# A change to a kernel

A Trainium2 kernel in raw Bass for eight cores. Each change is traced through the code before it is run; then its result is given, and at the end why.

## The inputs

From the reference program:

~~~python
kernel_name = 'mk_seq_postln_d1_jaxref_1024_54949a'
def setup_inputs(seed: int = 0):
    np.random.seed(seed)
    _w = jnp.asarray
    def _L0_attn_setup():
        import jax, jax.numpy as jnp
        import numpy as np
        DT = 1.0
        N_HEAD = 16
        key = jax.random.key(seed)
        ks = jax.random.split(key, 10)
        B, T, D = (2, 2048, 1024)
        s = 1.0 / np.sqrt(D)
        return {'x': jax.random.normal(ks[0], (B, T, D), dtype=jnp.float32), 'Wq': jax.random.uniform(ks[1], (D, D), jnp.float32, -s, s), 'bq': jnp.zeros((D,), jnp.float32), 'Wk': jax.random.uniform(ks[2], (D, D), jnp.float32, -s, s), 'bk': jnp.zeros((D,), jnp.float32), 'Wv': jax.random.uniform(ks[3], (D, D), jnp.float32, -s, s), 'bv': jnp.zeros((D,), jnp.float32), 'Wo': jax.random.uniform(ks[4], (D, D), jnp.float32, -s, s), 'bo': jnp.zeros((D,), jnp.float32), 'alpha': jnp.float32(0.01)}
    _L0_attn_in = _L0_attn_setup()
    def _L0_ffn_setup():
        import jax, jax.numpy as jnp
        import numpy as np
        BLOCK = 16
        _GRID = jnp.array([0.0, 0.5, 1.0, 1.5, 2.0, 3.0, 4.0, 6.0], dtype=jnp.float32)
        _MID = jnp.array([0.25, 0.75, 1.25, 1.75, 2.5, 3.5, 5.0], dtype=jnp.float32)
        def fp4_quant_dequant(x):
            shape = x.shape
            xb = x.reshape(shape[:-1] + (shape[-1] // BLOCK, BLOCK))
            scale = jnp.max(jnp.abs(xb), axis=-1, keepdims=True) / 6.0
            scale = jnp.maximum(scale, jnp.float32(1e-12))
            xn = xb / scale
            idx = jnp.searchsorted(_MID, jnp.abs(xn))
            q = _GRID[idx] * jnp.sign(xn) * scale
            return q.reshape(shape)
        def fp4_linear(x, w):
            xq = fp4_quant_dequant(x)
            wq = fp4_quant_dequant(w)
            return jnp.einsum('bsk,nk->bsn', xq, wq)
        key = jax.random.key(seed)
        k1, k2, k3, k4 = jax.random.split(key, 4)
        H, I = (1024, 2816)
        x = jax.random.normal(k1, (4, 4096, H), dtype=jnp.float32)
        w_gate = jax.random.normal(k2, (I, H), dtype=jnp.float32) * 0.02
        w_up = jax.random.normal(k3, (I, H), dtype=jnp.float32) * 0.02
        w_down = jax.random.normal(k4, (H, I), dtype=jnp.float32) * 0.02
        return {'x': x, 'w_gate': w_gate, 'w_up': w_up, 'w_down': w_down}
    _L0_ffn_in = _L0_ffn_setup()
    _d = {
        "L0_attn_x": _L0_attn_in["x"],
        "L0_attn_Wq": _L0_attn_in["Wq"],
        "L0_attn_bq": _L0_attn_in["bq"],
        "L0_attn_Wk": _L0_attn_in["Wk"],
        "L0_attn_bk": _L0_attn_in["bk"],
        "L0_attn_Wv": _L0_attn_in["Wv"],
        "L0_attn_bv": _L0_attn_in["bv"],
        "L0_attn_Wo": _L0_attn_in["Wo"],
        "L0_attn_bo": _L0_attn_in["bo"],
        "L0_attn_alpha": _L0_attn_in["alpha"],
        "L0_ffn_w_gate": _L0_ffn_in["w_gate"],
        "L0_ffn_w_up": _L0_ffn_in["w_up"],
        "L0_ffn_w_down": _L0_ffn_in["w_down"],
    }
    _x0 = _d["L0_attn_x"]
    _d["L0_attn_x"] = jax.random.normal(jax.random.fold_in(jax.random.key(seed), 1), (8, 2048, 1024), dtype=_x0.dtype)
    del _x0
    return _d
~~~

## The kernel

This version passes the check below. Parts that the changes do not touch are left out, as marked.

~~~python
import numpy as np
import concourse.bass as bass
import concourse.mybir as mybir
from concourse.bass_utils import run_bass_kernel_spmd
from contextlib import ExitStack
F32 = mybir.dt.float32
BF16 = mybir.dt.bfloat16
U16 = mybir.dt.uint16
AF = mybir.ActivationFunctionType
ALU = mybir.AluOpType
AX = mybir.AxisListType
T = 2048
D = 1024
NP = 8
NTT = T // 128
NCT = D // 128
QC = 512
NQC = T // QC
I_FF = 2816
HF = I_FF // 2
NIT = I_FF // 128
EPS = 1e-5
S_MUL = 2.0 ** 63 / 6.0
S_MIN = 1e-12 * 2.0 ** 63
X_MUL = (1.0 - 2.0 ** -24) * 2.0 ** -63
Q_MUL = 2.0 ** 63
class Sem:
    def __init__(self, nc, es, name):
        self.h = es.enter_context(nc.semaphore(name))
        self.n = 0
class Tok:
    def __init__(self, sem, at, seq):
        self.sem = sem
        self.at = at
        self.seq = seq
        self.val = None
class Prog:
    ENGS = ("tensor", "vector", "scalar", "gpsimd", "sync")
    def __init__(self):
        self.ops = {e: [] for e in self.ENGS}
        self.own = {}
        self.seq = 0
    def op(self, eng, at, fn, waits=(), sem=None, k=1, signal=True):
        self.seq += 1
        if sem is None and signal:
            sem = self.own[eng]
        tok = Tok(sem, at, self.seq) if sem is not None else None
        waits = [t for t in waits if t is not None]
        for t in waits:
            assert (t.at, t.seq) < (at, self.seq), (eng, t.at, at)
        self.ops[eng].append((at, self.seq, fn, waits, sem, k, tok))
        return tok
    def finish(self):
        for eng in self.ENGS:
            self.ops[eng].sort(key=lambda o: (o[0], o[1]))
            for (_, _, _, _, sem, k, tok) in self.ops[eng]:
                if sem is not None:
                    sem.n += k
                    tok.val = sem.n
    def emit(self, eng, e):
        done = {}
        for (_, _, fn, waits, sem, k, _) in self.ops[eng]:
            need = {}
            for t in waits:
                if t.val > need.get(t.sem, (0,))[0]:
                    need[t.sem] = (t.val, t.sem.h)
            for s, (v, h) in need.items():
                if v > done.get(s, 0):
                    e.wait_ge(h, v)
                    done[s] = v
            i = fn(e)
            if sem is not None:
                i.then_inc(sem.h, k)
def build_program():
    nc = bass.Bass("TRN2", target_bir_lowering=False)
    dram = lambda n, s, dt=F32, kind="ExternalInput": nc.dram_tensor(n, s, dt, kind=kind).ap()
# ... lines 77 to 101 left out
    with es:
        for e, n in (("tensor", "sT"), ("vector", "sV"), ("scalar", "sA"), ("gpsimd", "sG")):
            p.own[e] = Sem(nc, es, n)
        sem = lambda n: Sem(nc, es, n)
        sems = lambda n, k: [Sem(nc, es, f"{n}{i}") for i in range(k)]
        BASE = 16384
        KB = 1024
        def sb(name, cols, dt, off):
            size = cols * (4 if dt == F32 else 2)
            assert off % 32 == 0 and BASE + off + size <= 229344, (name, off, size)
            return nc.alloc_sbuf_tensor_at(name, [128, cols], dt, offset=BASE + off).ap()
        O_C = 0
        O_X = 17 * KB
        O_AT = O_X + 32 * KB
        O_R1 = O_AT + 32 * KB
        O_R2 = O_R1 + 44 * KB
        O_EV = O_R2 + 48 * KB
        O_QZ = O_EV + 10 * KB
        bqs = sb("bqs", NCT, F32, O_C)
        bq8 = sb("bq8", NCT, F32, O_C + 32)
        bks = sb("bks", NCT, F32, O_C + 64)
        aneg = sb("aneg", 1, F32, O_C + 96)
        nhalf = sb("nhalf", 1, F32, O_C + 128)
        stat = sb("stat", 64, F32, O_C + 384)
        one33 = sb("one33", 128, BF16, O_C + 640)
        bo33 = sb("bo33", D, BF16, O_C + 1 * KB)
        bvb = sb("bvb", D, F32, O_C + 5 * KB)
        tab = sb("tab", 1944, F32, O_C + 9 * KB)
        xT = sb("xTs", NCT * T, BF16, O_X).rearrange("p (q c t) -> p q c t", q=NQC, t=QC)
        attnT = sb("attnT", NP * T, BF16, O_AT).rearrange("p (c t) -> p c t", t=T)
        wqk = [[sb(f"wqk{s}{w}", NCT * 128, BF16, O_R1 + (2 * s + w) * 2 * KB)
                .rearrange("p (c m) -> p c m", m=128) for w in range(2)] for s in range(2)]
        wvs = sb("wvs", NCT * 512, BF16, O_R1 + 8 * KB).rearrange("p (c m) -> p c m", m=512)
        VW = NTT * 4 * 144
        Vt = [sb("V0", VW, BF16, O_R1 + 16 * KB), sb("V1", VW, BF16, O_R2)]
        VV = [v.rearrange("p (k n d) -> p k n d", n=4, d=144) for v in Vt]
        KT = [sb("KT0", T, BF16, O_R1 + 34 * KB), sb("KT1", T, BF16, O_R2 + 18 * KB)]
        QR = [[sb(f"Q{i}{n}", QC, BF16, o + n * KB) for n in range(4)]
              for i, o in enumerate((O_R2 + 22 * KB, O_R2 + 26 * KB, O_R1 + 38 * KB))]
        PTR = 5
        PT = [sb(f"PT{i}", 2 * QC, BF16, O_R2 + (30 + 2 * i) * KB) for i in range(PTR)]
        SD = [sb(f"SD{i}", 2 * QC, F32, O_R2 + (40 + 4 * i) * KB) for i in range(2)]
        AVs = [[sb(f"AV{h}{i}", QC, F32, O_EV + (4 * i + 2 * h) * KB) for h in range(2)]
               for i in range(2)]
        recD = sb("recD", QC, F32, O_EV + 8 * KB)
        cD = sb("cD", 8, F32, O_C + 192)
        cR = sb("cR", 8, F32, O_C + 224)
        wst = [sb(f"wst{i}", HF, F32, O_QZ + 5632 * i) for i in range(2)]
        wqo = [sb(f"wqo{i}", HF, BF16, O_QZ + 11264 + 2816 * i) for i in range(2)]
        wtr = [sb(f"wtr{i}", HF, BF16, O_QZ + 16896 + 2816 * i) for i in range(2)]
        qr = sb("qr", 88, F32, O_QZ + 22528)
        qs = sb("qs", 88, F32, O_QZ + 22880)
        ring = [sb(f"ring{i}", D, F32, O_X + 4 * KB * i) for i in range(4)]
        wo = sb("wos", NCT * D, BF16, O_X + 16 * KB).rearrange("p (c d) -> p c d", d=D)
        wdT = sb("wdT", NIT * D, BF16, O_X + 20 * KB).rearrange(
            "p (q i d) -> p q i d", i=NIT, d=128)
        wgT = sb("wgT", NIT * D, BF16, O_R1).rearrange("p (n c i) -> p n c i", c=NCT, i=128)
        wuT = sb("wuT", NIT * D, BF16, O_R1 + 44 * KB).rearrange(
            "p (n c i) -> p n c i", c=NCT, i=128)
        O_Z = O_R1 + 88 * KB
        x1qT = [sb(f"x1qT{i}", D, BF16, O_Z + 2 * KB * i).rearrange(
            "p (c t) -> p c t", t=128) for i in range(2)]
        hb = [sb(f"hb{i}", HF, F32, O_Z + 4 * KB + 5632 * i) for i in range(3)]
        hq = [sb(f"hq{i}", HF, BF16, O_Z + 20992 + 2816 * i) for i in range(2)]
        hqT = [sb(f"hqT{i}", I_FF, BF16, O_Z + 26624 + 5632 * i).rearrange(
            "p (i t) -> p i t", t=128) for i in range(2)]
        wrow = [sb(f"wrow{i}", D, F32, O_QZ + 4 * KB * i) for i in range(5)] + ring
        W_SLOT = [5, 6, 7, 8] + [(0, 1, 2, 3, 4, 5)[k % 6] for k in range(NTT - 4)]
        assert O_QZ == O_Z + 14 * KB
        stat2 = sb("stat2", 64, F32, O_C + 3 * KB)
        sg = [sb(f"sg{i}", QC, F32, O_C + 5 * KB + 2 * KB * i) for i in range(2)]
        x1q = [sb(f"x1q{i}", D, BF16, O_C + 9 * KB + 2 * KB * i) for i in range(2)]
        junk = sb("junk", D, BF16, O_C + 13 * KB)
        fr = sb("fr", 88, F32, O_C + 15 * KB)
        fs = sb("fs", 88, F32, O_C + 15 * KB + 384)
        ps = es.enter_context(nc.psum_tensor("ps", [128, 4096], F32)).ap()
        sc_ps = [ps[:, 1024 * i:1024 * (i + 1)] for i in range(3)]
        ps_ab = [ps[:, 3072:3584], ps[:, 3584:4096]]
# ... lines 180 to 182 left out
        TE, DV, AC, PO, SP = "tensor", "vector", "scalar", "gpsimd", "sync"
        op = p.op
        def quant_chain(src, xn, o, F, r, s):
# ... lines 186 to 192 left out
            return [
                (1.22 * k, lambda e: e.tensor_reduce(
                    out=r, in_=blk(src), axis=AX.X, op=ALU.max, apply_absolute_value=True)),
                (0.22, lambda e: e.tensor_scalar(
                    out=s, in0=r, scalar1=S_MUL, scalar2=S_MIN, op0=ALU.mult, op1=ALU.max)),
                (0.56 * k, lambda e: e.reciprocal(out=r, in_=s)),
                (1.23 * k, lambda e: e.scalar_tensor_tensor(
                    out=blk(xn), in0=blk(src), scalar=X_MUL, in1=bc(r),
                    op0=ALU.mult, op1=ALU.mult)),
                (0.69 * k, lambda e: e.tensor_scalar(
                    out=u, in0=hi, scalar1=32.0, scalar2=None, op0=ALU.add)),
                (0.43 * k, lambda e: e.tensor_scalar(
                    out=u, in0=u, scalar1=0xFFC0, scalar2=None, op0=ALU.bitwise_and)),
                (1.23 * k, lambda e: e.scalar_tensor_tensor(
                    out=blk(o), in0=blk(o), scalar=Q_MUL, in1=bc(s),
                    op0=ALU.mult, op1=ALU.mult)),
            ]
        d_x = sems("dX", 4)
# ... lines 211 to 213 left out
        def load_x(c, a):
            t_x[c] = op(PO, a, lambda e: e.dma_start(
                out=xT[:, c], in_=xT_h[c].rearrange("p (c t) -> p c t", t=QC)),
                sem=d_x[c], k=16)
        def load_qk(hp, a, free):
            s = hp % 2
            for w, h in ((0, wq_h), (1, wk_h)):
                t_w[hp] = op(PO, a, lambda e, w=w, h=h: e.dma_start(
                    out=wqk[s][w], in_=h[hp].rearrange("p (c m) -> p c m", m=128)),
                    [free], sem=d_w[s], k=16)
        def load_v(g, a, free):
            t_v[g] = op(PO, a, lambda e: e.dma_start(
                out=wvs, in_=wv_h[g].rearrange("p (c m) -> p c m", m=512)),
                [free], sem=d_v, k=16)
        load_qk(0, -104, None)
        load_x(0, -103)
        load_v(0, -102, None)
        load_x(1, -101)
        load_x(2, -100)
        load_x(3, -99)
        load_qk(1, -98, None)
        d_c = sem("dC")
        for dst, src in ((bqs, bq_h), (bks, bk_h), (aneg, al_h)):
            t_c = op(SP, -100, lambda e, dst=dst, src=src: e.dma_start(out=dst, in_=src),
                     sem=d_c, k=16)
        bof = sb("bof", D, F32, O_R2 + 40 * KB)
        boh = sb("boh", D, F32, O_R2 + 44 * KB)
        d_b = sem("dB")
        t_b = op(SP, -96, lambda e: e.dma_start(out=bvb, in_=bv_h), [t_x[0]], sem=d_b, k=16)
        d_o = sem("dO")
        for r0 in (0, 32):
            t_o = op(SP, -96, lambda e, r0=r0: e.dma_start(
                out=bof[r0:r0 + 1, :], in_=bo_h), [t_x[0]], sem=d_o, k=16)
        iota = lambda c0, pat, base, cm: op(
            PO, -97, lambda e: e.iota(out=tab[:, c0[0]:c0[1]], pattern=pat, base=base,
                                      channel_multiplier=cm,
                                      allow_small_or_imprecise_dtypes=True))
        iota((0, 384), [[1, 384]], -128, -1)
        iota((384, 896), [[1, 512]], 0, 0)
        iota((896, 1408), [[-1, 512]], 511, 0)
        iota((1408, 1664), [[-1, 256]], 255, 0)
        iota((1664, 1920), [[1, 256]], 0, 0)
        iota((1920, 1932), [[128, 12]], 128, -1)
        op(PO, -97, lambda e: e.memset(nhalf, -0.5))
        t_i = iota((1932, 1944), [[128, 12]], 1, 1)
        for v in Vt:
            t_one = op(DV, -95.5, lambda e, v=v: e.memset(
                v.rearrange("p (k d) -> p k d", d=72)[:, :, 64:72], 1.0))
        op(DV, -95.5, lambda e: e.memset(one33, 1.0))
        op(DV, -95.5, lambda e: e.tensor_scalar(
            out=bq8, in0=bqs, scalar1=0.125, scalar2=None, op0=ALU.mult), [t_c])
        t1 = op(DV, -95.5, lambda e: e.tensor_scalar(
            out=aneg, in0=aneg, scalar1=-1.0, scalar2=None, op0=ALU.mult), [t_c])
        t2 = op(DV, -95.5, lambda e: e.scalar_tensor_tensor(
            out=tab, in0=tab, scalar=-1.0, in1=tab, op0=ALU.mult, op1=ALU.max), [t_i])
        t3 = op(AC, -95, lambda e: e.activation(
            out=tab, in_=tab, func=AF.Exp, scale=aneg[:, 0:1]), [t1, t2])
        t_tab = op(DV, -94, lambda e: e.tensor_scalar(
            out=tab[:, 384:1920], in0=tab[:, 384:1920], scalar1=0.125, scalar2=None,
            op0=ALU.mult), [t3])
        toep = tab[:, 0:384]
        strB = tab[:, 384:896]
        strA = tab[:, 896:1408]
        strM = tab[:, 1408:1920]
        sclB = tab[:, 1920:1932]
        sclA = tab[:, 1932:1944]
        b0 = op(DV, -94.0, lambda e: e.memset(bo33[0:64, :], 0.0))
        b1 = op(DV, -93.8, lambda e: e.tensor_copy(out=bo33[0:1, :], in_=bof[0:1, :]),
                [b0, t_o])
        b2 = op(DV, -93.7, lambda e: e.tensor_copy(out=bo33[32:33, :], in_=bof[32:33, :]),
                [b1])
        b3 = op(DV, -93.6, lambda e: e.tensor_copy(out=boh[32:33, :], in_=bo33[32:33, :]), [b2])
        t_bo = op(DV, -93.5, lambda e: e.tensor_tensor(
            out=bo33[32:33, :], in0=bof[32:33, :], in1=boh[32:33, :], op=ALU.subtract), [b3])
        units = [(hp, qc) for hp in range(NP) for qc in range(NQC)]
        NU = len(units)
        def at(u, j):
            return 16 * u + j
# ... lines 292 to 297 left out
        BUF = [(j - (j > 7)) % 2 for j in range(16)]
        durs = []
        def dv(a, dur, fn, waits):
            durs.append((a, dur))
            return op(DV, a, fn, waits)
# ... lines 303 to 308 left out
        first_jobs.append(("Q", 0, 2))
        jobs = {u: [] for u in range(NU)}
        jobs[0] = [("K", 1, 0), ("K", 1, 1)]
        jobs[1] = [("Q", 0, 3), ("K", 1, 2)]
        jobs[2] = [("Q", 1, 0), ("K", 1, 3)]
        jobs[3] = [("Q", 1, 1)]
        vj = [("V", 1, t) for t in range(NTT)]
        for u in range(NU - 2):
            if u < 16:
                jobs[u] += vj[:1]
# ... lines 319 to 328 left out
        PB, DB = 4, 5
# ... lines 330 to 339 left out
        def put_proj(job, keys, bi=PB):
# ... lines 341 to 351 left out
            for i in range(NCT):
# ... lines 353 to 362 left out
                last = i == NCT - 1
                tok = op(TE, kk, fn, ft + need if i == 0 else [], signal=last)
            ke = kk + 0.1
            if kind == "V":
                f = dv(ke, 0.69, lambda e: e.tensor_tensor(
                    out=VV[g][:, tt].rearrange("p n (h d) -> p n h d", d=72)[:, :, :, 0:64],
                    in0=pt.rearrange("p (n h d) -> p n h d", n=4, h=2),
                    in1=bvb[:, g * 512:(g + 1) * 512].rearrange("p (n h d) -> p n h d", n=4, h=2),
                    op=ALU.add), [tok, t_b])
                v_tok[(g, tt)] = f
            elif kind == "K":
                f = dv(ke, 0.75, lambda e: e.tensor_scalar(
                    out=KT[hp % 2][:, c * 512:(c + 1) * 512], in0=pt,
                    scalar1=bks[:, hp:hp + 1], scalar2=None, op0=ALU.add),
                    [tok, t_c, slot_last.get(hp - 2)])
                k_tok[(hp, c)] = f
            else:
                if bi == PB:
                    ke += 2.2
                qs_ = QR[(4 * hp + c) % 3]
                old = q_last.get(4 * hp + c - 3)
                f = op(AC, ke, lambda e: e.activation(
                    out=qs_[0], in_=pt, func=AF.Identity,
                    bias=bq8[:, hp:hp + 1], scale=0.125), [tok, t_tab, old])
                q_tok[(hp, c, 0)] = f
                for n, ok, st in ((3, True, strM), (1, c > 0, strB), (2, c < 3, strA)):
                    if ok:
                        ke += 0.05
                        f = dv(ke, 0.75, lambda e, n=n, st=st: e.scalar_tensor_tensor(
                            out=qs_[n], in0=pt, scalar=bqs[:, hp:hp + 1], in1=st,
                            op0=ALU.add, op1=ALU.mult), [f, old])
                        q_tok[(hp, c, n)] = f
            bfree[bi] = ([f], ke)
# ... lines 396 to 398 left out
            if kind == "V" and g == 0 and tt == NTT - 1:
                load_v(1, ke + 0.1, tok)
        def score(u, kt, half, n, q0, q1, out, a, need, signal):
            hp, r0 = units[u][0], 64 * half
            return op(TE, a, lambda e: e.matmul(
                out=out, lhsT=KT[hp % 2][r0:r0 + 64, kt * 128:(kt + 1) * 128],
                rhs=QR[u % 3][n][r0:r0 + 64, q0:q1], start=True, stop=True,
                tile_position=(r0, 0)), need, signal=signal)
        def put_score(u, j, nominal):
            hp, qc = units[u]
# ... lines 409 to 425 left out
            if need_d:
# ... lines 427 to 429 left out
                tok = d_a[0] = score(u, 4 * qc + b, h, 0, q0, q0 + 256,
                                     dt[:, 256 * h:256 * h + 256], k0, need_d, True)
            if st[0] == "N":
                order = (1, 0) if j % 4 == 0 else (0, 1)
                for half in order:
                    tk = score(u, st[1], half, n, 0, 512, pt[:, half * 512:half * 512 + 512],
                               k0, need if half == order[0] else [], half == order[1])
            else:
                q0 = 256 if j == 3 else 0
                for i, k in enumerate(st[1:]):
                    for half in range(2):
                        c0 = 512 * half + 256 * i
                        tk = score(u, k, half, n, q0, q0 + 256, pt[:, c0:c0 + 256], k0,
                                   need if i + half == 0 else [], i + half == 2)
            s_tok[(u, j)] = (tk, k0)
            free_at[buf] = 1e9
            if j % 4 == 1:
                n = b // 2
                old = sd_exp[n]
                km = max(k0 + 0.3, old.at + 0.02 if old is not None else -1e9)
                x0 = 128 * (1 - b % 2)
                f = dv(km, 0.69, lambda e: e.tensor_tensor(
                    out=SD[n][:, 512 * (b % 2):512 * (b % 2) + 512].rearrange(
                        "p (h q) -> p h q", h=2),
                    in0=dt.rearrange("p (h q) -> p h q", h=2),
                    in1=toep[:, x0:x0 + 256].unsqueeze(1).broadcast_to([128, 2, 256]),
                    op=ALU.mult), [tok, t_tab, old, t_bo if u == 0 else None])
                bfree[DB] = ([f], km)
                s_tok[(u, 8 * n + 7)] = (f, km)
            slot_last[hp] = tk
            q_last[u] = tk
        d_a = [None]
        pt_n = [0]
        pt_free = [None] * PTR
        evac = {}
        norm = {}
        ex_last = [-50.0]
        av_at = [-50.0]
        def put_exp(u, j):
            hp, qc = units[u]
            st = steps[u][j]
            exp_put.add((u, j))
            tok, a0 = s_tok[(u, j)]
            k0 = max(ex_last[0] + 0.02, at(u, j) + 1.0, a0 + 0.05)
            ri = pt_n[0] % PTR
            pt_n[0] += 1
            if pt_free[ri] is not None:
                k0 = max(k0, pt_free[ri].at + 0.02)
            ex_last[0] = k0
            need = [tok, pt_free[ri], t_tab]
            if st[0] == "D":
                f = op(AC, k0, lambda e: e.activation(
                    out=PT[ri], in_=SD[j // 8], func=AF.Exp), need)
                sd_exp[j // 8] = f
            else:
                src = sc_ps[BUF[j]]
                if st[0] == "N":
                    m = 4 * qc - st[1] - 1 if st[1] < 4 * qc else st[1] - 4 * qc - 4
                    scl = (sclB if st[1] < 4 * qc else sclA)[:, m:m + 1]
                    f = op(AC, k0, lambda e: e.activation(
                        out=PT[ri], in_=src, func=AF.Exp, scale=scl), need)
                else:
                    for i in range(2):
                        m = 1 - i if j == 3 else i
                        scl = (sclB if j == 3 else sclA)[:, m:m + 1]
                        part = lambda t, i=i: t.rearrange("p (h q) -> p h q", h=2)[
                            :, :, 256 * i:256 * i + 256]
                        f = op(AC, k0, lambda e, scl=scl, part=part: e.activation(
                            out=part(PT[ri]), in_=part(src), func=AF.Exp, scale=scl),
                            need if i == 0 else [], signal=i == 1)
                free_tok[BUF[j]], free_at[BUF[j]] = [f], k0
            g = hp // 4
            first, last = j == 0, j == 15
            need = [f] + [v_tok[(g, k)] for k in st[1:]] + [t_one if u == 0 and first else None]
            ka = max([k0 + (2.6 if first else 0.5), av_at[0] + 0.02]
                     + [t.at + 0.02 for t in need if t is not None])
            if first and u > 0:
                need = need + evac[u - 1]
                ka = max([ka] + [t.at + 0.02 for t in evac[u - 1]])
            if st[0] == "N":
                prods = [(h, st[1], 512 * h, 0, 512) for h in range(2)]
            else:
                q0 = 256 if j in (3, 15) else 0
                prods = [(h, k, 512 * h + 256 * i if st[0] == "F" else 256 * h + 512 * i, q0, 256)
                         for i, k in enumerate(st[1:]) for h in range(2)]
            for i, (h, k, c0, q0, w) in enumerate(prods):
                tok = op(TE, ka, lambda e, h=h, k=k, c0=c0, q0=q0, w=w: e.matmul(
                    out=ps_ab[h][:, q0:q0 + w], lhsT=VV[g][:, k, hp % 4, 8 * h:8 * h + 128],
                    rhs=PT[ri][:, c0:c0 + w], start=first, stop=j > 12,
                    skip_group_check=True), need if i == 0 else [], signal=i == len(prods) - 1)
            av_at[0] = ka
            pt_free[ri] = tok
            av_last[hp] = tok
            if last:
                put_norm(u, ka, tok)
        d_n1 = sem("dN1")
        d_n2 = sem("dN2")
        d_n3 = sem("dN3")
        d_n4 = sem("dN4")
        recip = [None]
        def put_norm(u, ka, av):
            hp, qc = units[u]
            s = u % 2
            ev = []
            for half in range(2):
                ev.append(dv(ka + 0.1 + 0.01 * half, 0.68, lambda e, half=half: e.tensor_copy(
                    out=AVs[s][half], in_=ps_ab[half]), [av, norm.get(u - 2)]))
            evac[u] = ev
            for half, row in enumerate((64, 56)):
                t1 = op(PO, ka + 0.5, lambda e, half=half, row=row: e.dma_start(
                    out=den_d[s:s + 1, half * QC:(half + 1) * QC],
                    in_=AVs[s][half][row:row + 1, :]), ev, sem=d_n1, k=16)
            t2 = op(PO, ka + 0.6, lambda e: e.dma_start(
                out=cD, in_=den_d[s].rearrange("(p j) -> p j", j=8)), [t1, recip[0]],
                sem=d_n2, k=16)
            kr = ka + 8.0 if u < NU - 1 else ka + 19.0
            t3 = dv(kr, 0.15, lambda e: e.reciprocal(out=cR, in_=cD), [t2, rec_st[0]])
            recip[0] = t3
            t4 = op(PO, kr + 0.1, lambda e: e.dma_start(
                out=rec_d[s].rearrange("(p j) -> p j", j=8), in_=cR), [t3], sem=d_n3, k=16)
            rec_st[0] = t4
            for half in range(2):
                t5 = op(PO, kr + 0.2, lambda e, half=half: e.dma_start(
                    out=recD[64 * half:64 * half + 64, :],
                    in_=rec_d[s:s + 1, half * QC:(half + 1) * QC].broadcast_to([64, QC])),
                    [t4, norm.get(u - 1)], sem=d_n4, k=16)
            km = ka + 18.0 if u < NU - 1 else ka + 33.0
            for half in range(2):
                lo = slice(64 * half, 64 * half + 64)
                norm[u] = dv(km + 0.1 * half, 0.68, lambda e, half=half, lo=lo: e.tensor_tensor(
                    out=attnT[lo, hp, qc * QC:(qc + 1) * QC], in0=AVs[s][half][lo, :],
                    in1=recD[lo, :], op=ALU.mult), [t5])
        rec_st = [None]
        for i, job in enumerate(first_jobs):
            put_proj(job, [-48.0 + 2.0 * i] * 8, bi=(4, 5, 0, 1, 2, 3)[i % 6])
        for i in range(2):
            free_tok[i] = bfree[2 * i][0] + bfree[2 * i + 1][0]
            free_at[i] = max(bfree[2 * i][1], bfree[2 * i + 1][1])
        exps = [(u, j) for u in range(NU) for j in range(16)]
        xi = 0
        def drain(cond):
            nonlocal xi
            while cond():
                put_exp(*exps[xi])
                xi += 1
        seq = []
        for u in range(NU):
            for j in range(16):
                if steps[u][j][0] != "D":
                    seq.append((at(u, j) - 0.98, "S", u, j))
            n = len(jobs[u])
            for i, job in enumerate(jobs[u]):
                b_ = at(u, 4 * (i * 4 // n) + 0.6)
                seq.append((b_, "P", job, [b_ + x for x in (0, 0, 0, 1, 1, 1, 2, 2)]))
        seq.sort(key=lambda t: t[0])
        for nominal, kind, a_, b_ in seq:
            if kind == "P":
                put_proj(a_, b_)
            else:
                drain(lambda: free_at[BUF[b_]] > 1e8
                      or a_ > 0 and b_ % 4 == 0 and (a_ - 1, 8 * (b_ // 8) + 7) not in exp_put)
                put_score(a_, b_, nominal)
        drain(lambda: xi < len(exps))
        A_END = ex_last[0] + 4.0
        t_attn = [norm[u] for u in range(NU - 4, NU)]
        wg_r = wg_h.rearrange("(n q) c -> n q c", q=128)
        wu_r = wu_h.rearrange("(n q) c -> n q c", q=128)
# ... lines 597 to 608 left out
        U_US, P_US = 1.27, 0.95
# ... lines 610 to 612 left out
        def fill_gaps(slack):
            t, i, out, ka = t_of(-18.0), 0, [], -18.0
            while i < len(durs) and durs[i][0] <= ka:
                i += 1
            for _, _, F in chunks:
                for d, _ in quant_chain(wst[0][:, 0:F], wst[0][:, 0:F], wqo[0][:, 0:F], F, qr, qs):
                    while i < len(durs) and t + d > t_of(durs[i][0]) + slack:
                        t = max(t, t_of(durs[i][0])) + durs[i][1]
                        ka = durs[i][0]
                        i += 1
                    nk = durs[i][0] if i < len(durs) else 1e9
                    ka = max(ka + 1e-5, min(k_of(t), nk - 0.005))
                    out.append((ka, k_of(t)))
                    t += d
            return out, k_of(t)
        for slack in (0.2, 0.4, 0.6, 0.8, 1.0, 1.5, 2.0, 3.0, 5.0, 8.0):
            places, q_end = fill_gaps(slack)
            if q_end < at(NU - 1, 2):
                break
        places = iter(places)
# ... lines 633 to 635 left out
        def w_load(k, a):
            src, _, F = chunks[k]
            loads[k] = op(SP, a, lambda e: e.dma_start(out=wst[k % 2][:, 0:F], in_=src),
                          [w_read.get(k - 2), t_x[3] if k < 2 else None],
                          sem=d_wl[k % 2], k=16)
        w_load(0, -40.0)
        w_load(1, -39.9)
        prev = None
        for k, (src, dst, F) in enumerate(chunks):
# ... lines 645 to 647 left out
            for n, (dur, fn) in enumerate(quant_chain(x, x, o, F, qr, qs)):
# ... lines 649 to 651 left out
                if n == 4:
                    need.append(w_tr.get(k - 2))
                prev = op(DV, nxt[0], fn, need)
                nxt = next(places, (nxt[0] + 1e-5, q_end))
                cur = nxt[0]
                if n == 4:
                    w_read[k] = prev
                    if k + 2 < len(chunks):
                        w_load(k + 2, cur)
            t3 = wtr[s][:, 0:F].rearrange("p (c i) -> p c i", i=128)
            w_tr[k] = op(SP, cur + 0.1, lambda e, t3=t3, o=o: e.dma_start_transpose(
                out=t3, in_=o), [prev, w_st.get(k - 2)], sem=d_wt[s], k=16)
            w_st[k] = op(SP, cur + 5.0, lambda e, dst=dst, s=s, F=F: e.dma_start(
                out=dst, in_=wtr[s][:, 0:F]), [w_tr[k]], sem=d_ws[s], k=16)
        W_DONE = cur + 5.0
        t_ws = [w_st[len(chunks) - 2], w_st[len(chunks) - 1]]
        t_wgu = [w_st[2 * NIT - 2], w_st[2 * NIT - 1]]
        assert W_DONE < A_END, (W_DONE, A_END, slack)
        X0 = A_END + 10.0
        SLOT = 0.222
        gate = t_attn + [prev] + t_ws + [av_last[NP - 1]]
        pe_gate = list(free_tok[0]) + list(free_tok[1])
        started = set()
        def fop(eng, a, fn, waits=(), sem=None, k=1, signal=True):
            waits = list(waits)
            if eng not in started:
                started.add(eng)
                waits += gate if eng == SP else pe_gate
            return op(eng, a, fn, waits, sem=sem, k=k, signal=signal)
        d_wo = sem("dWO")
        t_pj = proj_last["all"]
        t_wo = op(PO, at(30, 9), lambda e: e.dma_start(
            out=wo, in_=wo_h.rearrange("p (c d) -> p c d", d=D)), [t_pj], sem=d_wo, k=16)
        SEG = [(0, 4), (4, 4), (8, 3), (11, 4), (15, 4), (19, 3)]
# ... lines 686 to 713 left out
        class Chain:
            def __init__(self, ready, ops, done):
                self.ready = ready
                self.ops = ops
                self.toks = []
                self.done = done
                self.end = None
            def step(self):
                dur, fn, extra = self.ops[len(self.toks)]
                a = max(dve[0], self.ready)
                tk = fop(DV, a, fn, [self.toks[-1] if self.toks else fchain[0]] + extra())
                fchain[0] = tk
                self.toks.append(tk)
                dve[0] = a + dur
                if len(self.toks) == len(self.ops):
                    self.end = dve[0]
                    queue.remove(self)
                    self.done(tk, dve[0])
        def fill(until):
            while queue:
                c = queue[0]
                a = max(dve[0], c.ready)
                if a + c.ops[len(c.toks)][0] * 0.5 > until:
                    return
                c.step()
        def urgent(t, dur, fn, waits):
            fill(t)
            a = max([t, dve[0]] + [w.at + 0.001 for w in waits if w is not None])
            tk = fop(DV, a, fn, waits)
            dve[0] = a + dur
            return tk, a + dur
        def force(c, n):
            while len(c.toks) < n:
                queue[0].step()
        junk_tok = [None]
        ln_n = [0]
        def layer_norm(x, t, tk):
            st = 8 * (ln_n[0] % 8)
            ln_n[0] += 1
            c = lambda i: stat[:, st + i:st + i + 1]
            a1 = fop(AC, t, lambda e: e.activation(
                out=junk, in_=x, func=AF.Identity, accum_out=c(0)), [tk, junk_tok[0]])
            a2 = fop(AC, t + 0.01, lambda e: e.activation(
                out=junk, in_=x, func=AF.Square, accum_out=c(1)), [a1])
            junk_tok[0] = a2
            t += 2.2
            ts = lambda o, i, m, b_: (lambda e: e.tensor_scalar(
                out=c(o), in0=c(i), scalar1=m, scalar2=b_, op0=ALU.mult, op1=ALU.add))
            tt = lambda o, i, j, f: (lambda e: e.tensor_tensor(
                out=c(o), in0=c(i), in1=j, op=f))
            g1 = fop(PO, t, ts(2, 0, -1.0 / D, 0.0), [a2])
            g2 = fop(PO, t, ts(3, 1, 1.0 / D, EPS), [g1])
            g3 = fop(PO, t, tt(4, 2, c(2), ALU.mult), [g2])
            g4 = fop(PO, t, tt(5, 3, c(4), ALU.subtract), [g3])
            g5 = fop(PO, t, tt(6, 5, nhalf, ALU.pow), [g4])
            g6 = fop(PO, t, tt(7, 2, c(6), ALU.mult), [g5])
            n = fop(AC, t + 2.4, lambda e: e.activation(
                out=x, in_=x, func=AF.Identity, scale=c(6), bias=c(7)), [g6])
            return n, t + 3.7
        ln_w = [0]
        ln_done = [None] * 4
        def layer_norm_w(x, tk):
            o = 16 * (ln_w[0] % 4)
            ln_w[0] += 1
            c = lambda i, j=1: stat2[:, o + i:o + i + j]
            for h in range(2):
                tk, t = urgent(dve[0], 0.6, lambda e, h=h: e.bn_stats(
                    out=c(6 * h, 6), in_=x[:, 512 * h:512 * h + 512]), [tk, ln_done[o // 16]])
            tk, t = urgent(t, 0.1, lambda e: e.bn_aggr(out=c(12, 2), in_=c(0, 12)), [tk])
            tk, t = urgent(t, 0.1, lambda e: e.tensor_scalar(
                out=c(0), in0=c(12), scalar1=-1.0, scalar2=None, op0=ALU.mult), [tk])
            tk, t = urgent(t, 0.1, lambda e: e.tensor_scalar(
                out=c(1), in0=c(13), scalar1=EPS, scalar2=None, op0=ALU.add), [tk])
            tk = fop(PO, t + 0.05, lambda e: e.tensor_tensor(
                out=c(14), in0=c(1), in1=nhalf, op=ALU.pow), [tk])
            tk = fop(PO, t + 0.06, lambda e: e.tensor_tensor(
                out=c(15), in0=c(0), in1=c(14), op=ALU.mult), [tk])
            t += 1.0
            n = fop(AC, t + 0.05, lambda e: e.activation(
                out=x, in_=x, func=AF.Identity, scale=c(14), bias=c(15)), [tk])
            ln_done[o // 16] = n
            return n, t + 1.3
        y_free = [(None, 0.0), (None, 0.0)]
        y_n = [0]
        pe = [X0]
        w_free = {i: None for i in range(9)}
        x1_st = {}
        w_last = [None]
        def job_w(tt):
            s = W_SLOT[tt]
            row = wrow[s]
            if tt < 4:
                a = at(30, 1)
                ld = op(SP, a, lambda e: e.dma_start(out=row, in_=x_r[tt]),
                        [t_pj], sem=d_wl2[s], k=16)
            else:
                a = max(X0 - 8.0, pe[0] - 12.0,
                        w_free[s].at + 0.01 if w_free[s] else 0.0)
                ld = op(SP, a, lambda e: e.dma_start(out=row, in_=x_r[tt]),
                        [w_free[s]] if w_free[s] else [prev] + t_ws, sem=d_wl2[s], k=16)
            y = y_n[0] % 2
            y_n[0] += 1
            t0 = max(pe[0], y_free[y][1] + 0.01, a + 0.1)
            ya = ps_y[y]
            need = [t_wo, y_free[y][0], norm[NU - 4 + tt // 4], t_bo]
            for c in range(2):
                fop(TE, t0, lambda e, c=c: e.matmul(
                    out=ya[:, c * 512:(c + 1) * 512], lhsT=one33[0:33, :],
                    rhs=bo33[0:33, c * 512:(c + 1) * 512], start=True, stop=False),
                    need if c == 0 else [], signal=False)
            for i in range(NCT):
                for c in range(2):
                    last = i == NCT - 1 and c == 1
                    tk = fop(TE, t0, lambda e, i=i, c=c: e.matmul(
                        out=ya[:, c * 512:(c + 1) * 512],
                        lhsT=attnT[:, i, tt * 128:(tt + 1) * 128],
                        rhs=wo[:, i, c * 512:(c + 1) * 512],
                        start=False, stop=(i == NCT - 1)), [], signal=last)
            pe[0] = t0 + 18 * SLOT
            w_last[0] = tk
            rt, t = urgent(pe[0] + 0.05, 1.25, lambda e: e.tensor_tensor(
                out=row, in0=ya, in1=row, op=ALU.add), [tk, ld])
            y_free[y] = (rt, t)
            nt, t = layer_norm_w(row, rt)
            sv = fop(PO, t + 0.1, lambda e: e.dma_start(out=x1_r[tt], in_=row),
                     [nt], sem=d_ws2[s], k=16)
            x1_st[tt] = (sv, t + 3.5)
# ... lines 841 to 843 left out
        def take_ring():
            s = ring_n[0] % 3
            ring_n[0] += 1
            old = ring_user[s]
            if old is None:
                return s, w_free[6 + s]
            if isinstance(old, Chain):
                force(old, 5)
                return s, old.toks[4]
            return s, old
# ... lines 854 to 857 left out
        def start_x1(tt, t):
# ... lines 859 to 867 left out
            def done_(tok, t_):
                b_ = max([t_ + 0.05] + ([xt_last[tt - 2].at + 0.01] if tt >= 2 else []))
                x1q_tr[tt] = fop(SP, b_, lambda e: e.dma_start_transpose(
                    out=x1qT[q], in_=x1q[q]), [tok, xt_last.get(tt - 2)],
                    sem=d_xt[q], k=16)
                xt_at[tt] = b_ + 6.0
            ch = quant_chain(row, row, x1q[q], D, fr, fs)
            ex = [lambda: [ld], lambda: [], lambda: [], lambda: [],
                  lambda: [x1q_tr.get(tt - 2)], lambda: [], lambda: []]
            c = Chain(max(a, ts) + 5.0, [(d, f, x) for (d, f), x in zip(ch, ex)], done_)
            queue.append(c)
            x1_chain[tt] = c
            ring_user[s] = c
        HB_WAS = ((), (0,), (0, 1))
        HQ_WAS = ((1, 2), (2,))
        HQT_WAS = ((3, 4), (4,))
# ... lines 884 to 891 left out
        def segment(tt, ci, xt):
# ... lines 893 to 896 left out
            F = nn * 128
            half = ci // 3
            c0 = (n0 - 11 * half) * 128
            if ci % 3 == 0:
                h_n[0] += 1
# ... lines 902 to 905 left out
            for k_, (wT, pst, tw) in enumerate(((wgT, ps_g, t_wg), (wuT, ps_u, t_wu))):
                for i in range(NCT):
                    need = []
                    if i == 0:
                        need = [xt, tw[ci], silu_tok.get(n_ - 2) if k_ == 0
                                else mul_tok.get(n_ - 2)]
                        t0 = max([t0] + [w.at + 0.001 for w in need if w is not None])
                    last = i == NCT - 1
# ... lines 914 to 935 left out
                def done_(tok, t_):
                    fr_ = d_last.get(tt - 2)
                    b_ = max(t_ + 0.05, fr_.at + 0.01 if fr_ else 0.0)
                    was = [w_free[i] for i in HQT_WAS[tt % 2]] if tt < 2 else []
                    hq_tr[idx] = fop(SP, b_, lambda e: e.dma_start_transpose(
                        out=hqT[tt % 2][:, 11 * half:11 * half + 11, :], in_=hq[q]),
                        [tok, fr_] + was, sem=d_ht[half][tt % 2], k=16)
                    hq_at[idx] = b_ + 8.0
# ... lines 944 to 953 left out
        def job_g(tt):
            force(x1_chain[tt], 7)
            if tt >= 2:
                force(hcs[2 * tt - 3], 7)
            pe[0] = max(pe[0], xt_at[tt])
            for ci in range(6):
                tk = segment(tt, ci, x1q_tr[tt])
            xt_last[tt] = tk
# ... lines 962 to 1052 left out
        LAG = 1
# ... lines 1054 to 1060 left out
        END = pe[0] + 100.0
        for r in sorted(out_last):
            op(SP, END, lambda e, r=r: e.wait_ge(d_rs[r].h, d_rs[r].n), [], signal=False)
        for f in d_fin:
            op(SP, END, lambda e, f=f: e.wait_ge(f.h, f.n), [], signal=False)
        p.finish()
        with nc.Block() as block:
            @block.tensor
            def _(e):
                p.emit("tensor", e)
            @block.vector
            def _(e):
                p.emit("vector", e)
            @block.scalar
            def _(e):
                p.emit("scalar", e)
            @block.gpsimd
            def _(e):
                p.emit("gpsimd", e)
            @block.sync
            def _(e):
                p.emit("sync", e)
    return nc
def kernel(L0_attn_x, L0_attn_Wq, L0_attn_bq, L0_attn_Wk, L0_attn_bk,
# ... lines 1085 to 1088 left out
    B = x.shape[0]
    def pairs(w):
        return f32(np.asarray(w).T.reshape(NCT, 128, NP, 128).transpose(2, 1, 0, 3)
                   .reshape(NP, 128, NCT * 128))
    ins = {
# ... lines 1094 to 1100 left out
        "bv_b": f32(np.tile(np.asarray(L0_attn_bv).reshape(1, D), (128, 1))),
        "bo_b": f32(np.asarray(L0_attn_bo).reshape(1, D)),
        "alpha_b": f32(np.tile(np.asarray(L0_attn_alpha).reshape(1, 1), (128, 1))),
# ... lines 1104 to 1113 left out
~~~

## The check

Each version is built for the chip and then run in the instruction-level simulator with its race detector on. The run must end, and the outputs must be finite and agree with the reference within bounds. A version can fail by a data race, a semaphore race, a deadlock, NaN or inf, wrong values, a read of memory that it has not written, or a refusal by the build. The simulator fills memory that was never written with NaN and refuses most reads of bytes that still belong to an earlier tile.

## Change 1, to the kernel above

~~~diff
--- before.py
+++ after.py
@@ -146,6 +146,7 @@
         recD = sb("recD", QC, F32, O_EV + 8 * KB)
         cD = sb("cD", 8, F32, O_C + 192)
         cR = sb("cR", 8, F32, O_C + 224)
+        none8 = sb("none8", 8, F32, O_C + 256)
         wst = [sb(f"wst{i}", HF, F32, O_QZ + 5632 * i) for i in range(2)]
         wqo = [sb(f"wqo{i}", HF, BF16, O_QZ + 11264 + 2816 * i) for i in range(2)]
         wtr = [sb(f"wtr{i}", HF, BF16, O_QZ + 16896 + 2816 * i) for i in range(2)]
@@ -255,6 +256,7 @@
         iota((1664, 1920), [[1, 256]], 0, 0)
         iota((1920, 1932), [[128, 12]], 128, -1)
         op(PO, -97, lambda e: e.memset(nhalf, -0.5))
+        op(PO, -97, lambda e: e.memset(none8, -1.0))
         t_i = iota((1932, 1944), [[128, 12]], 1, 1)
         for v in Vt:
             t_one = op(DV, -95.5, lambda e, v=v: e.memset(
@@ -503,8 +505,9 @@
             need = [f] + [v_tok[(g, k)] for k in st[1:]] + [t_one if u == 0 and first else None]
             ka = max([k0 + (2.6 if first else 0.5), av_at[0] + 0.02]
                      + [t.at + 0.02 for t in need if t is not None])
+            own = [[], []]
             if first and u > 0:
-                need = need + evac[u - 1]
+                own = [[t] for t in evac[u - 1]]
                 ka = max([ka] + [t.at + 0.02 for t in evac[u - 1]])
             if st[0] == "N":
                 prods = [(h, st[1], 512 * h, 0, 512) for h in range(2)]
@@ -516,7 +519,8 @@
                 tok = op(TE, ka, lambda e, h=h, k=k, c0=c0, q0=q0, w=w: e.matmul(
                     out=ps_ab[h][:, q0:q0 + w], lhsT=VV[g][:, k, hp % 4, 8 * h:8 * h + 128],
                     rhs=PT[ri][:, c0:c0 + w], start=first, stop=j > 12,
-                    skip_group_check=True), need if i == 0 else [], signal=i == len(prods) - 1)
+                    skip_group_check=True), (need if i == 0 else []) + (own[h] if i < 2 else []),
+                    signal=i == len(prods) - 1)
             av_at[0] = ka
             pt_free[ri] = tok
             av_last[hp] = tok
@@ -542,18 +546,19 @@
             t2 = op(PO, ka + 0.6, lambda e: e.dma_start(
                 out=cD, in_=den_d[s].rearrange("(p j) -> p j", j=8)), [t1, recip[0]],
                 sem=d_n2, k=16)
-            kr = ka + 8.0 if u < NU - 1 else ka + 19.0
-            t3 = dv(kr, 0.15, lambda e: e.reciprocal(out=cR, in_=cD), [t2, rec_st[0]])
+            kr = ka + 2.1
+            t3 = op(PO, kr, lambda e: e.tensor_tensor(
+                out=cR, in0=cD, in1=none8, op=ALU.pow), [t2, rec_st[0]])
             recip[0] = t3
             t4 = op(PO, kr + 0.1, lambda e: e.dma_start(
                 out=rec_d[s].rearrange("(p j) -> p j", j=8), in_=cR), [t3], sem=d_n3, k=16)
             rec_st[0] = t4
             for half in range(2):
-                t5 = op(PO, kr + 0.2, lambda e, half=half: e.dma_start(
+                t5 = op(PO, kr + (0.2 if u < NU - 1 else 22.0), lambda e, half=half: e.dma_start(
                     out=recD[64 * half:64 * half + 64, :],
                     in_=rec_d[s:s + 1, half * QC:(half + 1) * QC].broadcast_to([64, QC])),
                     [t4, norm.get(u - 1)], sem=d_n4, k=16)
-            km = ka + 18.0 if u < NU - 1 else ka + 33.0
+            km = ka + {NU - 1: 33.0, NU - 2: 38.0}.get(u, 18.0)
             for half in range(2):
                 lo = slice(64 * half, 64 * half + 64)
                 norm[u] = dv(km + 0.1 * half, 0.68, lambda e, half=half, lo=lo: e.tensor_tensor(
@@ -780,15 +785,15 @@
                 tk, t = urgent(dve[0], 0.6, lambda e, h=h: e.bn_stats(
                     out=c(6 * h, 6), in_=x[:, 512 * h:512 * h + 512]), [tk, ln_done[o // 16]])
             tk, t = urgent(t, 0.1, lambda e: e.bn_aggr(out=c(12, 2), in_=c(0, 12)), [tk])
-            tk, t = urgent(t, 0.1, lambda e: e.tensor_scalar(
-                out=c(0), in0=c(12), scalar1=-1.0, scalar2=None, op0=ALU.mult), [tk])
-            tk, t = urgent(t, 0.1, lambda e: e.tensor_scalar(
-                out=c(1), in0=c(13), scalar1=EPS, scalar2=None, op0=ALU.add), [tk])
-            tk = fop(PO, t + 0.05, lambda e: e.tensor_tensor(
+            tk = fop(PO, t + 0.05, lambda e: e.tensor_scalar(
+                out=c(1), in0=c(13), scalar1=1.0, scalar2=EPS, op0=ALU.mult, op1=ALU.add), [tk])
+            tk = fop(PO, t + 0.06, lambda e: e.tensor_tensor(
                 out=c(14), in0=c(1), in1=nhalf, op=ALU.pow), [tk])
-            tk = fop(PO, t + 0.06, lambda e: e.tensor_tensor(
-                out=c(15), in0=c(0), in1=c(14), op=ALU.mult), [tk])
-            t += 1.0
+            tk = fop(PO, t + 0.07, lambda e: e.tensor_tensor(
+                out=c(0), in0=c(12), in1=c(14), op=ALU.mult), [tk])
+            tk = fop(PO, t + 0.08, lambda e: e.tensor_scalar(
+                out=c(15), in0=c(0), scalar1=-1.0, scalar2=0.0, op0=ALU.mult, op1=ALU.add), [tk])
+            t += 1.4
             n = fop(AC, t + 0.05, lambda e: e.activation(
                 out=x, in_=x, func=AF.Identity, scale=c(14), bias=c(15)), [tk])
             ln_done[o // 16] = n
~~~

### Trace

1. Hunks in order.
   - `none8`: new F32 tile, 8 columns at `O_C + 256`.
   - A Pool memset fills it with -1.0 before `t_i`.
   - `put_exp`: the `evac[u - 1]` waits are split, one token per half, over the first two matmuls into `ps_ab`.
   - `put_norm`: the reciprocal moves from DV to Pool as `pow` with `none8`; `kr` becomes `ka + 2.1`; the last unit's `t5` moves to `kr + 22.0`; `km` for unit 30 becomes `ka + 38.0`.
   - `layer_norm_w`: two DV operations become Pool operations, and columns 0, 1, 14, 15 of a `stat2` slot are produced in a new order.

2. Space for `none8`. Relative to `O_C`, `cD` takes bytes 192 to 224, `cR` 224 to 256 and `none8` 256 to 288; `stat` starts at 384 and `nhalf` takes 128 to 132. The printed later tiles reach no lower than `stat2` at 3 KB. No printed overlap exists, and the offset is a multiple of 32.

3. Is the memset of `none8` ordered before the first `pow`? `t3` waits `[t2, rec_st[0]]`, both DMA tokens, so no direct wait on `sG` stands there. The path for u = 0: `t_i` follows the memset on Pool, and its value on `sG` counts every earlier increment, the memset's included. DV's `t2` over `tab` waits `t_i`, AC's Exp waits that, `t_tab` waits the Exp, every exp waits `t_tab`, the AV matmul waits the exp, `ev` waits `av`, `t1` waits `ev`, `t2` waits `t1`, and the `pow` waits `t2`. The memset is therefore complete, not merely earlier in the queue. The GPSIMD warning in the Trainium skill about consecutive Pool instructions concerns partitions of different cores; here the order holds by semaphores regardless.

4. Is the `pow` legal? `cR`, `cD` and `none8` are all [128, 8] F32 in SBUF, with no PSUM operand. The kernel already uses `ALU.pow` on Pool in `tensor_tensor`, with `nhalf`. `cD` holds 128 × 8 = 1024 softmax denominators, from the ones columns of V, and x to the power -1 is the same reciprocal. Positive bases give no NaN.

5. Split evacuation waits. `evac[u - 1]` holds two tokens: half 0 read `ps_ab[0]` (columns 3072 to 3583, bank 6), half 1 read `ps_ab[1]` (bank 7). In an "N" step prods are h = 0, 1. In the other branch the inner loop is over h, so i = 0 has h = 0 and i = 1 has h = 1. Thus `own[h] if i < 2` gives each bank its own token before its first write. Later products for the same bank follow the waiting matmul on TE. Could PE writing bank 6 collide with DV reading bank 7? The PSUM page of the Trainium skill places collisions in the same bank and quadrant, so these two banks are independent. `ka` still exceeds both tokens' positions.

6. `cD` and `cR` reuse. `t2(u)` waits `recip[0]`, now the Pool token of `t3(u-1)`, so `cD` is not overwritten under a read. `t3(u)` waits `rec_st[0]`, the previous `t4`, so `cR` is not rewritten while its DMA reads it. `t4` waits `t3`, the completion of the Pool write. All three edges survive the engine change.

7. DRAM slots and semaphores. `den_d[s]` is rewritten by `t1(u)`; `t2(u-2)` was waited for by `t3(u-2)`, now on the same Pool stream. `rec_d[s]` is rewritten by `t4(u)`; the reads of `t5(u-2)` end before `norm(u-2)`, for which `t5(u-1)` waits on Pool before `t4(u)` is issued. For u = 31, `t5(30)` waits `norm[29]` first. `d_n1` grows by 32 per unit and `t2` waits for the full 32(u+1) before the next unit's issue. `d_n4` likewise: `t5(u)` waits `norm[u-1]`, which waited for the prior total. No increment of a later unit can fill an earlier wait.

8. Does the `assert` in `op` still hold? `t5(u)` sits at ka(u) + 2.3, and its dependency `norm[u-1]` at ka(u-1) + 18.1. It needs ka(u) - ka(u-1) above 15.8. For j = 15 the nominal `k0` is 16u + 16 and `ka` is 16u + 16.5, a step of 16, leaving 0.2. Possible shifts come from `ex_last`, `pt_free`, `v_tok` or the score position. The `first` delay of 2.6 at j = 0 puts `av_at` near 16u + 3.6, which steps 1 to 3 catch up; it does not reach j = 15. V tiles of group 1 are issued one per unit through u = 15, before hp 4 starts at u = 16. `SD` for j = 15 is prepared around j = 9 to 13. The score placement is partly left out, so this margin is the thinnest point, but the printed terms give 16 each time.

9. The tail. Take ka(30) = 496.5 and ka(31) = 512.5. `norm[30]` is at 534.5 and 534.6; `t5(31)` at 512.5 + 24.1 = 536.6 waits it; `norm[31]` at 545.5 waits `t5(31)`. Row tiles 8 to 11 need `norm[30]`: X0 is about 526, and eight tiles of 18 × 0.222 place tile 8 near 558, after 534.6. Tiles from 12 need `norm[31]`, unmoved. `gate` still contains both.

10. Does the later `norm[30]` meet a reuse of its buffers? `AVs` and `recD` lie at `O_Z + 4 KB` to `O_Z + 14 KB`, the area of `hb`, used only in the FFN; `norm[31]`, later, reads the same area and was already there at `ka + 33`. Slots 0 to 4 of `wrow` start at `O_QZ = O_Z + 14 KB`, just past `recD`; slots 5 to 8, which take the first four row tiles, are the `ring` tiles at `O_X`. The early row loads miss it.

11. Deadlock. Each engine's list is sorted by (at, seq) and each wait is asserted to be smaller in that pair, so one global order satisfies every wait. Pool stalling at `t2` for the `pow` costs time only. The removed DV reciprocal carried waits on `t2` and `rec_st`; `norm` waits `t5`, which implies both.

12. `layer_norm_w`. `bn_aggr` writes columns 12 and 13 after reading 0 to 11. Pool then writes c1 = var × 1 + EPS, c14 = c1^-0.5, c0 = mean × c14, c15 = -c0, each waiting its predecessor. That equals -mean × rstd. c0 and c1 are overwritten only after `bn_aggr`, by `tk`. Slot reuse waits `ln_done`, the activation that waited for the last Pool operation, so all four are finished. The two-operator `tensor_scalar` on Pool has the same form as `ts` in `layer_norm`.

13. Weighing. The riskiest new access is the `pow` reading `none8` without a direct wait; `[t_i]` on the DV operation over `tab` and the chain after it close that. The narrow 0.2 margin of `t5` against `norm[u-1]` is the remaining build risk, and the nominal step of 16 satisfies it. The forecast is a pass.

Verdict before the run: it passes the check (chance of passing: 86 in 100).

### Result

The version passed the check. It also gave the right result on a Trainium2 chip.

## Why change 1 passed

A near version was refused by the build:

~~~text
AssertionError: tensor_tensor on nc.gpsimd: divide with in0 dt.float32, in1 dt.float32 and out dt.float32 has no Pool-engine datapath: with a floating-point out the Pool engine runs only pow, or add, subtract and mult on floating-point inputs (neuron-cc: NCC_IBIR766 "the Pool engine only supports pow/add/subtract/mult for float TensorTensor", or NCC_IXCG966 / NCC_IXCG083 when in0 is a 32- or 64-bit integer); use nc.vector.tensor_tensor
  line 1082, in build_program: @block.gpsimd
  line 1084, in _: p.emit("gpsimd", e)
  line 71, in emit: i = fn(e)
  line 550, in <lambda>: t3 = op(PO, kr, lambda e: e.tensor_tensor(
~~~

From that version to this one:

~~~diff
--- before.py
+++ after.py
@@ -147,5 +147,5 @@
         cD = sb("cD", 8, F32, O_C + 192)
         cR = sb("cR", 8, F32, O_C + 224)
-        one8 = sb("one8", 8, F32, O_C + 256)
+        none8 = sb("none8", 8, F32, O_C + 256)
         wst = [sb(f"wst{i}", HF, F32, O_QZ + 5632 * i) for i in range(2)]
         wqo = [sb(f"wqo{i}", HF, BF16, O_QZ + 11264 + 2816 * i) for i in range(2)]
@@ -257,5 +257,5 @@
         iota((1920, 1932), [[128, 12]], 128, -1)
         op(PO, -97, lambda e: e.memset(nhalf, -0.5))
-        op(PO, -97, lambda e: e.memset(one8, 1.0))
+        op(PO, -97, lambda e: e.memset(none8, -1.0))
         t_i = iota((1932, 1944), [[128, 12]], 1, 1)
         for v in Vt:
@@ -549,5 +549,5 @@
             kr = ka + 2.1
             t3 = op(PO, kr, lambda e: e.tensor_tensor(
-                out=cR, in0=one8, in1=cD, op=ALU.divide), [t2, rec_st[0]])
+                out=cR, in0=cD, in1=none8, op=ALU.pow), [t2, rec_st[0]])
             recip[0] = t3
             t4 = op(PO, kr + 0.1, lambda e: e.dma_start(
~~~

The place where this change could most easily break is the reciprocal's move from the Vector engine to Pool. `e.reciprocal(out=cR, in_=cD)` becomes a Pool `tensor_tensor`, and the operation chosen decides whether the kernel builds at all. The line that keeps it right is `out=cR, in0=cD, in1=none8, op=ALU.pow`, with `none8` filled by `e.memset(none8, -1.0)`: a denominator raised to -1 is its reciprocal.

The near version wrote the same value as `in0=one8, in1=cD, op=ALU.divide`. The build refused it: with a floating-point output, Pool runs only pow, or add, subtract and mult on floating-point inputs. That rule comes from the message. The three differing places, the tile's name, its fill value and the `t3` operation, are the whole difference between the two versions.

The other edges hold in the code. `t_i` follows the memset on Pool, and the chain from `t_i` through `tab`, the exps, the AV matmuls, `ev`, `t1` and `t2` reaches `t3`. `[t2, rec_st[0]]` and `[t1, recip[0]]` still guard `cD` and `cR`. `own[h] if i < 2` gives each bank its own evacuation token before its first matmul.

The trace in hindsight. The forecast was right. Step 4 decided it: it took the legality of `pow` on Pool from the kernel's existing `ALU.pow` with `nhalf`, which the message confirms by naming pow as allowed.

Step 9 holds at "eight tiles of 18 × 0.222 place tile 8 near 558": 18 × 0.222 is 3.996, so eight tiles add about 32 to its own 526. The sum is 558, and 534.6 is earlier, so the step stands. 

Steps 8 and 9 rested partly on left-out score placement and on estimated positions. The pass settles step 8's doubt, the margin of `t5` against `norm[u-1]`, since the `assert` in `op` did not fire.

To carry over. When an elementwise operation moves to Pool, check that Pool has that very ALU operation for the operand and output dtypes: per the message, float `tensor_tensor` there allows pow, add, subtract and mult, not divide. Then check that the waits on its scratch tiles moved with it.
